# A change to a kernel

A Trainium2 kernel in raw Bass. Each change is traced through the code before it is run; then its result is given, and at the end why.

## The inputs

From the reference program:

~~~python
kernel_name = 'mk_macaron_d1_jaxref_r4_59a0f5'
~~~

The reference program's inputs, by name, type and shape:

~~~text
L0_attn_x: float32 [8, 1024, 256]
L0_attn_W: float32 [256, 256]
L0_attn_k_norm_w: float32 [16]
L0_attn_o_norm_w: float32 [256]
L0_attn_o_norm_b: float32 [256]
L0_attn_eta_raw: float32 [16]
L0_attn_lam_logit: float32 [16]
L0_ffn_wf: float32 [256, 256]
L0_ffn_uf: float32 [256, 256]
L0_ffn_bf: float32 [256]
L0_ffn_wi: float32 [256, 256]
L0_ffn_ui: float32 [256, 256]
L0_ffn_bi: float32 [256]
L0_ffn_wc: float32 [256, 256]
L0_ffn_uc: float32 [256, 256]
L0_ffn_bc: float32 [256]
L0_ffn_wo: float32 [256, 256]
L0_ffn_uo: float32 [256, 256]
L0_ffn_bo: float32 [256]
L0_ffn_in_c: float32 [256]
~~~

## The kernel

This version passes the check below. Parts that the changes do not touch are left out, as marked.

~~~python
from contextlib import ExitStack
import concourse.bass as bass
from concourse import mybir
F32 = mybir.dt.float32
I32 = mybir.dt.int32
ALU = mybir.AluOpType
ACT = mybir.ActivationFunctionType
AX = mybir.AxisListType
P = 128
B, L, D, H = 8, 1024, 256, 16
HD = D // H
KT = D // P
NB = L // P
C = 8
SUB = C // 2
CH = P // C
# ... lines 17 to 22 left out
ROW = EF_W + KG_W + P
WF, WI, WC, WO, WS, UF, UI, UC, UO = range(9)
class Link:
    def __init__(self, eng, sem, base):
        self.eng, self.sem, self.at = eng, sem, base
    def __call__(self, ins):
        ins.then_inc(self.sem, 1)
        self.at = self.at + 1
        return self.at
    def wait(self):
        self.eng.wait_ge(self.sem, self.at)
    def wait_pos(self):
        wait_pos(self.eng, self.sem, self.at)
RSQRT_OPS = 11
LN_OPS = RSQRT_OPS + 1
def rsqrt(eng, link, y, x, a, src, eps, scale, ops):
    for k in ops:
        if k == 0:
            ins = eng.tensor_scalar(x, src, scale, eps, ALU.mult, ALU.add)
        elif k == 1:
            ins = eng.tensor_scalar(y.bitcast(I32), x.bitcast(I32), -0.5, MAGIC, ALU.mult, ALU.add)
        elif k % 3 == 2:
            ins = eng.tensor_tensor(a, y, y, ALU.mult)
        elif k % 3 == 0:
            ins = eng.scalar_tensor_tensor(out=a, in0=a, scalar=-0.5, in1=x, op0=ALU.mult, op1=ALU.mult)
        else:
            ins = eng.scalar_tensor_tensor(out=y, in0=a, scalar=1.5, in1=y, op0=ALU.add, op1=ALU.mult)
# ... lines 50 to 52 left out
class LayerNorm:
    def __init__(self, stats, unread, name, sem):
# ... lines 55 to 57 left out
        self.summed, self.spread, self.means = (sem(f"{name}_{k}") for k in ("summed", "spread", "means"))
        self.found, self.applied = sem(f"{name}_found"), sem(f"{name}_applied")
    def sums(self, act, n, src, tiles):
        def mean(b):
            act.activation(self.unread[:, b % 2, :], src[:, b, :], ACT.Copy, scale=-1.0 / D,
                           accum_out=self.neg_mean[:, b:b + 1]).then_inc(self.summed, 1)
        def distance(b):
            act.wait_ge(self.summed, 8 * n + b + 1)
            wait_pos(act, self.spread, 8 * n + b - 1)
            act.activation(self.unread[:, 2 + b % 2, :], src[:, b, :], ACT.Square, bias=self.neg_mean[:, b:b + 1],
                           accum_out=self.total[:, b:b + 1]).then_inc(self.spread, 1)
# ... lines 69 to 76 left out
    def coefficients(self, dve, n, ops=range(LN_OPS)):
        link = Link(dve, self.found, n * LN_OPS + ops[0])
        if ops[0] == 0:
            dve.wait_ge(self.spread, 8 * (n + 1))
# ... lines 81 to 86 left out
    def coefficients_bn(self, dve, n, src, stats):
        link = Link(dve, self.bn_done, 16 * n)
# ... lines 89 to 95 left out
        link = Link(dve, self.found, n * LN_OPS)
        rsqrt(dve, link, self.rs, self.x, self.a, stats[:, :, 7], LN_EPS, 1.0, range(RSQRT_OPS))
        link.wait()
        link(dve.scalar_tensor_tensor(out=self.nm, in0=stats[:, :, 6], scalar=-1.0, in1=self.rs,
                                      op0=ALU.mult, op1=ALU.mult))
    def apply(self, act, n, dst, src, tiles):
        act.wait_ge(self.found, (n + 1) * LN_OPS)
        for b in tiles:
            act.activation(dst[:, b, :], src[:, b, :], ACT.Identity, bias=self.nm[:, b:b + 1],
                           scale=self.rs[:, b:b + 1]).then_inc(self.applied, 1)
class Block:
    def __init__(self, u, p):
        self.u, self.p, self.n = u, p, 2 * u + p
        self.fixed = isinstance(u, int)
        self.real = not self.fixed or 0 <= self.n < NB
        self.landed = 16 * (u + 1) if self.fixed else 16 * u + 16
    def ahead(self, d):
        q = (self.p + d) % 2
        return Block(self.u + (self.p + d - q) // 2, q)
    @property
    def reuses(self):
        return not self.fixed or self.n >= 2
def wait_pos(eng, sem, value):
    if not isinstance(value, int) or value > 0:
        eng.wait_ge(sem, value)
def build(nc, x, weights, cols, rows, lanes, out):
    ctx = ExitStack()
    with ctx:
        def sb(name, shape):
            return ctx.enter_context(nc.sbuf_tensor(name, shape, F32))[:]
        def sem(name):
            return ctx.enter_context(nc.semaphore(name))
        x1_d = nc.dram_tensor("x1_scratch", (NB, P, B, D), F32).ap()
        efk_d = nc.dram_tensor("efk_scratch", (NB, P, ROW), F32).ap()
        x_v = x.rearrange("b (n p) d -> n p b d", p=P)
# ... lines 131 to 141 left out
        dots = sb("dots", [P, CH, C, C])
# ... lines 143 to 145 left out
            return io[:, k * B * D:(k + 1) * B * D].rearrange("p (b d) -> p b d", b=B)
        xn, xt = rows_of(0), [rows_of(3), rows_of(4)]
        xnT = [io[:, k * B * D:(k + 1) * B * D].rearrange("p (k b c) -> p k b c", k=KT, b=B) for k in (1, 2)]
        gates = [sb(f"gates{q}", [P, 3, D]) for q in range(2)]
        cst = sb("cst", [P, D])
        fc = sb("fc", [P, D])
        ig = sb("ig", [P, D])
        cterm = sb("cterm", [P, D])
        hs = [sb(f"hs{j}", [P, 2, D]) for j in range(2)]
        stats_buf = [sb(f"ln_stats{k}", [P, 7, B]) for k in range(2)]
        unread = sb("ln_unread", [P, 4, D])
        bn_buf = sb("ln_bn", [P, B, 8])
        efk = [sb(f"efk{p}", [P, ROW]) for p in range(2)]
        area = sb("area", [P, 6 * B * D])
        prod_v = sb("prod_v", [P, (SUB - 1) * CH * 2 * HD])
        prod_g = sb("prod_g", [P, 2, SUB * CH * 2 * HD])
        sums = prod_v[:, 0:CH * 2 * HD].rearrange("p (n w) -> p n w", w=2 * HD)
        def part(n, w=B * D):
            return area[:, n * B * D:n * B * D + w]
        def ef_of(buf):
            return buf[:, 0:EF_W].rearrange("p (n i w) -> p n i w", i=C, w=2 * HD)
        def kg_of(buf):
            return buf[:, EF_W:EF_W + KG_W].rearrange("p (t d) -> p t d", d=HD)
        def alpha_of(buf):
            return buf[:, EF_W + KG_W:ROW]
        def diagonal(v, m):
            return v[:, :, m * C:m * C + (C - m - 1) * (C + 1) + 1:C + 1]
        ps = [ctx.enter_context(nc.psum_tensor(f"ps{k}", [P, 512], F32))[:] for k in range(8)]
        fi_b, g_b = ps[0:2], ps[2:4]
        w_in, v_in, id_z, id_d, cs, ca, cu, cb = (sem(f"set_{s}") for s in
                                                  ("w_in", "v_in", "id_zero", "ident", "vec", "act", "uc", "gc"))
        with nc.Block() as block:
            @block.sync
            def _(sp):
                sp.dma_start(colv[:], cols).then_inc(v_in, 16)
                sp.dma_start(lanev[:], lanes).then_inc(v_in, 16)
                sp.dma_start(rowv[:], rows.rearrange("(o r) d -> o r d", o=1).to_broadcast([P, 4, D])).then_inc(v_in, 16)
                for w in range(9):
                    sp.dma_start(wt[:, w], weights[w].rearrange("(k p) m -> p k m", p=P)).then_inc(w_in, 16)
            @block.gpsimd
            def _(pool):
                nc.gpsimd.memset(ident[:], 0.0).then_inc(id_z, 1)
                pool.wait_ge(id_z, 1)
                nc.gpsimd.affine_select(out=ident[:], in_=ident[:], compare_op=ALU.not_equal, fill=1.0, base=0,
                                        pattern=[[-1, P]], channel_multiplier=1).then_inc(id_d, 1)
            @block.scalar
            def _(act):
                act.wait_ge(v_in, 48)
                nc.scalar.activation(sc[:, 0:1], lanev[:, 0:1], ACT.Sigmoid).then_inc(ca, 1)
                nc.scalar.activation(sc[:, 1:2], lanev[:, 1:2], ACT.Tanh).then_inc(ca, 1)
            @block.tensor
            def _(pe):
                pe.wait_ge(w_in, 16 * 9)
                pe.wait_ge(v_in, 48)
                for g, u in enumerate((UF, UI, UC)):
                    for m in range(KT):
                        for k in range(KT):
                            mm = pe.matmul(ps[0][:, g * KT + m:g * KT + m + 1], wt[:, u, k, m * P:(m + 1) * P],
                                           colv[:, 3, k:k + 1], start=(k == 0), stop=(k == KT - 1))
                mm.then_inc(cu, 1)
            @block.vector
            def _(dve):
                link = Link(dve, cs, 0)
# ... lines 209 to 221 left out
                link(dve.memset(dots, 0.0))
# ... lines 223 to 236 left out
        class Ffn:
            def __init__(self, tag, tr_b, ct_b, h_b, freed):
                self.tr_b, self.ct_b, self.h_b, self.freed = tr_b, ct_b, h_b, freed
                self.ln = LayerNorm(stats_buf[0], unread, f"{tag}_ln", sem)
                self.tr_full, self.xnT_done = sem(f"{tag}_tr_full"), sem(f"{tag}_xnT_done")
                self.fi_full, self.fi_read = sem(f"{tag}_fi_full"), sem(f"{tag}_fi_read")
                self.g_full, self.g_read = sem(f"{tag}_g_full"), sem(f"{tag}_g_read")
                self.products, self.c_done = sem(f"{tag}_fc_ig"), sem(f"{tag}_c_done")
                self.ct_full, self.h_full = sem(f"{tag}_ct_full"), sem(f"{tag}_h_full")
                self.h_read, self.h_act, self.x_done = sem(f"{tag}_h_read"), sem(f"{tag}_h_act"), sem(f"{tag}_x_done")
# ... lines 247 to 257 left out
            def act_front(self, act, b, fills):
                for j in fills:
                    k, r = j // 2, j % 2
                    if j == 0 and b.reuses:
                        act.wait_ge(self.h_full, 4 * (b.n - 1))
# ... lines 263 to 265 left out
            def act_apply(self, act, b, tiles):
                if tiles[0] == 0:
                    wait_pos(act, self.tr_full, 4 * b.n)
                self.ln.apply(act, b.n, xn, xt[b.p], tiles)
# ... lines 270 to 336 left out
            def pe_h(self, pe, b, j, e):
                if e == 0:
                    if j == 0:
                        pe.wait_ge(self.fi_read, 8 * b.n + 8)
                    if j == 2:
                        if self.h_b[2] is self.tr_b[0]:
                            pe.wait_ge(self.xnT_done, 4 * (b.n + (2 if b.ahead(1).real else 1)))
                        else:
                            pe.wait_ge(self.g_read, 8 * b.n + 8)
                for k in range(KT):
                    mm = pe.matmul(self.h_b[j][:, e * D:(e + 1) * D], xnT[b.p][:, k, 2 * j + e, :], wt[:, WO, k, :],
                                   start=(e == 0 and k == 0), stop=(k == KT - 1), skip_group_check=True)
                if e == 1:
                    mm.then_inc(self.h_full, 1)
            def dve_cterm(self, dve, b):
                dve.wait_ge(self.ct_full, b.n + 1)
                dve.tensor_tensor(cterm, self.ct_b[:, 0:D], rowv[:, 0, :], ALU.add).then_inc(self.h_read, 1)
            def dve_h(self, dve, b, j):
                dve.wait_ge(self.h_full, 4 * b.n + j + 1)
                dve.wait_ge(self.h_read, 5 * b.n + 1)
                wait_pos(dve, self.x_done, 4 * b.n + j - 1)
                dve.tensor_tensor(hs[j % 2], self.h_b[j].rearrange("p (e d) -> p e d", e=2),
                                  cterm.unsqueeze(1).to_broadcast([P, 2, D]), ALU.add).then_inc(self.h_read, 1)
            def act_h(self, act, b, j):
                act.wait_ge(self.h_read, 5 * b.n + j + 2)
                act.activation(hs[j % 2], hs[j % 2], ACT.Tanh).then_inc(self.h_act, 1)
            def dve_x(self, dve, b, j):
                dve.wait_ge(self.h_act, 4 * b.n + j + 1)
                v = xt[b.p][:, 2 * j:2 * j + 2, :]
                dve.scalar_tensor_tensor(out=v, in0=hs[j % 2], scalar=0.5, in1=v,
                                         op0=ALU.mult, op1=ALU.add).then_inc(self.x_done, 1)
        def by_turns(name):
            return [sem(f"{name}{p}") for p in range(2)]
        ff = Ffn("f1", ps[4:6], g_b[0], [fi_b[0], fi_b[1], ps[4], ps[5]], (2, 3))
        pr_b = ps[6:8]
        x_in, x_out, e_out = by_turns("p1_x_in"), by_turns("p1_x_out"), by_turns("p1_e_out")
        ln2 = LayerNorm(stats_buf[1], None, "p1_ln2", sem)
        ln2.bn_done = sem("p1_ln2_bn")
        pr_full, pr_read, sq_done, ms_done = (sem(f"p1_{k}") for k in ("pr_full", "pr_read", "sq_done", "ms_done"))
        key_done, scaled, solved, prods_g, xb_done, squared = (
            sem(f"p1_{k}") for k in ("key_done", "scaled", "solved", "prods_g", "xb_done", "squared"))
        xn2 = part(0).rearrange("p (b d) -> p b d", b=B)
        xn2T = part(1).rearrange("p (k b c) -> p k b c", k=KT, b=B)
        kk = part(3)
        kl = [part(4).rearrange("p (t d) -> p t d", d=HD), part(5).rearrange("p (t d) -> p t d", d=HD)]
        ms = sb("ms", [P, 3, P])
        MS_OPS = 1 + RSQRT_OPS
        PR = 16
        ALPHA, DOTS, INNER = 2, C, 2 * (SUB - 1)
        ROWS = 2 * SUB
        SOLVE = ALPHA + DOTS + INNER + ROWS + INNER
        FILLS = C - 1 + SUB
        def by_head(v):
            return v.rearrange("p (g d) -> p g d", d=HD)
        def prep_dve(dve, b, slot):
            n = b.n
            if slot == 0:
                dve.wait_ge(ff.x_done, 4 * (n + 1))
                ln2.coefficients_bn(dve, n, xt[b.p], bn_buf)
            elif slot == 4:
                link = Link(dve, ms_done, n * MS_OPS)
                dve.wait_ge(sq_done, n + 1)
                link(dve.tensor_reduce(ms[:, 0, :], by_head(kk), AX.X, ALU.add))
            elif slot == 5:
                link = Link(dve, ms_done, n * MS_OPS + 1)
                link.wait()
                rsqrt(dve, link, ms[:, 0, :], ms[:, 1, :], ms[:, 2, :], ms[:, 0, :], RMS_EPS, 1.0 / HD, range(RSQRT_OPS))
        def prep_pool(pool, b, slot):
            n = b.n
            if slot == 1:
                pool.wait_ge(ln2.applied, 8 * (n + 1))
                pool.tensor_tensor(xt[b.p], xt[b.p], rowv[:, 2:3, :].to_broadcast([P, B, D]), ALU.add).then_inc(xb_done, 1)
            elif slot == 3:
                pool.wait_ge(pr_full, PR * n + 4)
                pool.wait_ge(sq_done, n + 1)
                pool.tensor_tensor(xn2, xn2, rowv[:, 3:4, :].to_broadcast([P, B, D]), ALU.mult).then_inc(key_done, 1)
            elif slot == 5:
                pool.wait_ge(ms_done, (n + 1) * MS_OPS)
                pool.wait_ge(key_done, 2 * n + 1)
                pool.tensor_tensor(by_head(kk), by_head(part(0)),
                                   ms[:, 0, :].unsqueeze(2).to_broadcast([P, P, HD]), ALU.mult).then_inc(key_done, 1)
        def prep_pe(pe, b, slot):
# ... lines 419 to 440 left out
            elif slot in (5, 7):
# ... lines 442 to 445 left out
                src, base = (part(2), 8) if slot == 5 else (kk, 12)
                v = src.rearrange("p (g d) -> p d g", d=HD)
                for j in range(4):
                    dst = empty(base + j)
# ... lines 450 to 452 left out
        def prep_act(act, b, slot):
# ... lines 454 to 457 left out
            if slot == 1:
                wait_pos(act, key_done, 2 * n)
                ln2.apply(act, n, xn2, xt[b.p], range(8))
# ... lines 461 to 470 left out
            elif slot == 5:
                if b.reuses:
                    act.wait_ge(e_out[b.p], b.ahead(-2).landed)
                f = efk[b.p][:, 0:EF_W].rearrange("p (t w) -> p w t", w=2 * HD)
                for j in range(4):
                    act.copy(f[:, HD + 4 * j:HD + 4 * j + 4, :],
                             full(8 + j).rearrange("p (d t) -> p d t", d=4)).then_inc(pr_read, 1)
            elif slot == 7:
                if b.reuses:
                    act.wait_ge(solved, SOLVE * (n - 1))
                    act.wait_ge(prods_g, FILLS * (n - 1))
                    act.wait_ge(scaled, 2 * C * (n - 1))
                k = kl[b.p].rearrange("p t d -> p d t")
                for j in range(4):
                    act.copy(k[:, 4 * j:4 * j + 4, :],
                             full(12 + j).rearrange("p (d t) -> p d t", d=4)).then_inc(pr_read, 1)
        def solve_act(act, b, piece):
            n, p = b.n, b.p
            k4 = kl[p].rearrange("p (n i) d -> p n i d", i=C)
            if piece == "square":
                act.wait_ge(pr_read, PR * (n + 1))
                act.activation(efk[p][:, EF_W:EF_W + KG_W], part(4 + p), ACT.Square).then_inc(squared, 1)
            elif piece[0] == "ef":
                i = piece[1]
                act.activation(ef_of(efk[p])[:, :, i, 0:HD], k4[:, :, i, :], ACT.Copy,
                               scale=lam_p[:, i:i + 1]).then_inc(scaled, 1)
# ... lines 497 to 503 stand in the diff
            v = prod_g[:, g % 2, :]
            if g < C - 1:
                v = v[:, 0:CH * (C - 1 - g) * HD].rearrange("p (n i d) -> p n i d", i=C - 1 - g, d=HD)
            else:
# ... lines 508 to 514 stand in the diff
            for g in fills:
                if g == 0:
                    pool.wait_ge(pr_read, PR * (n + 1))
                if g < 2:
                    wait_pos(pool, solved, drained(n - 1, FILLS - 2 + (FILLS + g) % 2))
                elif g == C - 1:
                    pool.wait_ge(solved, SOLVE * n + ALPHA + DOTS + INNER)
                else:
                    pool.wait_ge(solved, drained(n, g - 2))
                v, _ = fill(n, g)
                if g < C - 1:
                    m = g + 1
                    pool.tensor_tensor(v, k4[:, :, m:C, :], k4[:, :, 0:C - m, :], ALU.mult).then_inc(prods_g, 1)
                else:
                    i = SUB + g - (C - 1)
                    pool.tensor_tensor(v, ef_of(efk[p])[:, :, 0:SUB, :],
                                       dots[:, :, i, 0:SUB].unsqueeze(3).to_broadcast([P, CH, SUB, 2 * HD]),
                                       ALU.mult).then_inc(prods_g, 1)
        def solve_dve(dve, b, piece):
            n, p = b.n, b.p
# ... lines 535 to 544 stand in the diff
            elif piece[0] == "dots":
                m = piece[1]
                v, there = fill(n, m - 1)
# ... lines 548 to 554 stand in the diff
                link = Link(dve, solved, base + ALPHA + DOTS + half * (INNER + ROWS) + 2 * j)
                rows_i, at = SUB - 1 - j, SUB * half + j
                if (half, j) == (0, 0):
                    dve.wait_ge(scaled, 2 * C * n + C)
                link.wait()
                prod = prod_v[:, 0:rows_i * CH * 2 * HD].rearrange("p (n i w) -> p n i w", i=rows_i, w=2 * HD)
                link(dve.tensor_tensor(prod, ef[:, :, at:at + 1, :].to_broadcast([P, CH, rows_i, 2 * HD]),
                                       dots[:, :, at + 1:at + 1 + rows_i, at:at + 1].to_broadcast([P, CH, rows_i, 2 * HD]),
                                       ALU.mult))
                link.wait()
                v = ef[:, :, at + 1:at + 1 + rows_i, :]
                link(dve.tensor_tensor(v, v, prod, ALU.add))
            elif piece[0] == "row":
                i = piece[1]
                g = C - 1 + i - SUB
                link = Link(dve, solved, drained(n, g) - 1)
                link.wait()
                v, there = fill(n, g)
                dve.wait_ge(prods_g, there)
# ... lines 574 to 589 stand in the diff
            for b in blocks(2):
# ... lines 591 to 603 stand in the diff
            sp.wait_ge(scaled, 2 * C * (b.n + 1))
# ... lines 605 to 611 stand in the diff
                    if t == 0 and b.ahead(-1).real:
                        for j in (2, 3):
                            ff.dve_h(dve, b.ahead(-1), j)
                        for j in (2, 3):
                            ff.dve_x(dve, b.ahead(-1), j)
                    if b.ahead(-1).real:
# ... lines 618 to 641 stand in the diff
                for t in range(8):
                    if b.real:
                        ff.pe_step(pe, b, t)
                    if t == 0 and b.ahead(-1).real:
                        for j in (2, 3):
                            for e in range(2):
                                ff.pe_h(pe, b.ahead(-1), j, e)
                    if b.ahead(-1).real:
                        prep_pe(pe, b.ahead(-1), t)
                if b.real:
                    for e in range(2):
                        ff.pe_h(pe, b, 0, e)
                    ff.pe_cterm(pe, b)
                    for e in range(2):
                        ff.pe_h(pe, b, 1, e)
                    if b.ahead(1).real:
                        ff.pe_front(pe, b.ahead(1), range(4))
        def first_act(act):
            def norm(b, tiles):
                if tiles[0] == 0:
                    act.wait_ge(x_in[b.p], b.landed)
                ff.ln.sums(act, b.n, xt[b.p], tiles)
            norm(Block(0, 0), range(8))
            ff.act_apply(act, Block(0, 0), range(8))
            ff.act_front(act, Block(0, 0), range(4))
            for b in blocks(NB + 1):
                for t in range(8):
                    if b.real:
                        ff.act_step(act, b, t)
                    if t == 0 and b.ahead(-1).real:
                        for j in (2, 3):
                            ff.act_h(act, b.ahead(-1), j)
# ... lines 674 to 680 stand in the diff
                            norm(b.ahead(1), range(4 * (t - 4), 4 * (t - 4) + 4))
                        if t == 7:
                            ff.act_apply(act, b.ahead(1), range(8))
                if b.real:
                    if b.ahead(1).real:
                        ff.act_front(act, b.ahead(1), range(4))
                    for j in (0, 1):
                        ff.act_h(act, b, j)
# ... lines 689 to 696 stand in the diff
            if b.fixed and b.n == 0:
                return e0_in, 16
            return e_in[1 - b.p], b.ahead(-1).landed
        ln3 = LayerNorm(stats_buf[1], prod_g[:, 0, 0:4 * D].rearrange("p (k d) -> p k d", d=D), "p2_ln", sem)
        p_done, r_done, f_done, v_raw, v_done, s_kept, s_full, y_done = (
            sem(f"p2_{k}") for k in ("p_done", "r_done", "f_done", "v_raw", "v_done", "s_kept", "s_full", "y_done"))
        yt_full, yt_read, post_done = (sem(f"p2_{k}") for k in ("yt_full", "yt_read", "post_done"))
        PW = C * HD * (HD + 1)
        prods = area[:, 0:PW].rearrange("p (j v d) -> p j v d", j=C, d=HD + 1)
        at = PW
        vout = [area[:, at + h * C * P:at + (h + 1) * C * P].rearrange("p (j c) -> p j c", j=C) for h in range(2)]
        at += 2 * C * P
        kept = [area[:, at + h * P:at + (h + 1) * P] for h in range(2)]
        at += 2 * P
        wrow = [area[:, at + p * KG_W:at + (p + 1) * KG_W] for p in range(2)]
        wb = [w.rearrange("p (n j v) -> p n j v", j=C, v=HD) for w in wrow]
        at += 2 * KG_W
        ytok = area[:, at:at + B * D]
        yb = ytok.rearrange("p (b d) -> p b d", b=B)
        SLOTS = 4 * CH
        STEP = 7
        H0 = 8 * STEP
        A_LAG, D_LAG = (0, 1), 2
        def steps_of(j):
            return slice(SUB * j, SUB * (j + 1))
        def delta_dve(dve, b, ch, h, j):
            c, cols_h = CH * b.n + ch, slice(VH * h, VH * (h + 1))
            if j == 0:
                if (ch, h) == (0, 0):
                    dve.wait_ge(*lanes_in(b))
                    if b.fixed and b.n == 1:
                        dve.wait_ge(scaled, 2 * C * (NB - 1))
                dve.wait_ge(s_full, 2 * c + h + 1)
                dve.tensor_tensor(prods[:, :, cols_h, 0:HD],
                                  st_b[h][:, 0:P].rearrange("p (v d) -> p v d", d=HD).unsqueeze(1).to_broadcast([P, C, VH, HD]),
                                  ef_of(lane_buf(b))[:, ch, :, 0:HD].unsqueeze(2).to_broadcast([P, C, VH, HD]), ALU.mult) \
# ... lines 733 to 737 left out
        def delta_pool(pool, b, ch, h, j):
            c = CH * b.n + ch
            kg = kg_of(lane_buf(b)).rearrange("p (n i) d -> p n i d", i=C)[:, ch]
            pool.wait_ge(r_done, 4 * c + 2 * h + j + 1)
            pool.tensor_tensor(vout[h][:, steps_of(j), :].rearrange("p j (v d) -> p j v d", d=HD),
                               kg[:, steps_of(j), :].unsqueeze(2).to_broadcast([P, SUB, VH, HD]),
                               wb[b.p][:, ch, steps_of(j), VH * h:VH * (h + 1)].unsqueeze(3).to_broadcast([P, SUB, VH, HD]),
# ... lines 745 to 749 left out
        def copy_f(act, b, ch, h):
            c, cols_h = CH * b.n + ch, slice(VH * h, VH * (h + 1))
            if (ch, h) == (0, 0):
                act.wait_ge(*lanes_in(b))
                if b.fixed and b.n == 0:
                    act.wait_ge(pr_full, PR * NB)
                if b.reuses:
                    act.wait_ge(yt_full, 4 * (b.n - 1))
            wait_pos(act, r_done, 4 * (c - 1) + 2 * h + 2)
            act.copy(prods[:, :, cols_h, HD:HD + 1].rearrange("p j v o -> p j (v o)"),
                     ef_of(lane_buf(b))[:, ch, :, HD + VH * h:HD + VH * (h + 1)]).then_inc(f_done, 1)
        def delta_act(act, b, ch, h, j):
            c = CH * b.n + ch
            if j == 0:
                act.wait_ge(p_done, 2 * c + h + 1)
                act.activation(kept[h], st_b[h][:, 0:P], ACT.Copy, scale=lam_p[:, C - 1:C]).then_inc(s_kept, 1)
# ... lines 766 to 769 left out
                elif b.ahead(1).real:
                    copy_f(act, b.ahead(1), 0, 0)
        def delta_pe(pe, b, ch, h, j):
            c = CH * b.n + ch
            if j == 0:
                pe.wait_ge(s_kept, 2 * c + h + 1)
                pe.wait_ge(v_raw, 2 * c + h + 1)
                for i in range(1, SUB):
                    pe.matmul(st_b[h][:, 0:P], ident, vout[h][:, i, :], start=(i == 1), stop=False)
            else:
                pe.wait_ge(v_done, 4 * c + 2 * h + 1)
                for i in range(SUB, C):
# ... lines 782 to 784 left out
        def post_dve(dve, b, s):
            if s in (0, 1):
# ... lines 787 to 791 left out
                dve.tensor_tensor(v, v, alpha_of(lane_buf(b))[:, rows_s].unsqueeze(2).to_broadcast([P, P // 2, HD]), ALU.mult) \
# ... lines 793 to 796 left out
        def post_pool(pool, b, s):
# ... lines 798 to 802 left out
            if 36 <= s < 44:
                r = s - 36
                if r == 0:
                    pool.wait_ge(x1_in[p], b.landed)
                pool.wait_ge(post_done, 16 * n + r + 1)
                pool.tensor_tensor(xt[p][:, r, :], xt[p][:, r, :], yb[:, r, :], ALU.add).then_inc(post_done, 1)
        def post_pe(pe, b, s):
            if s in (3, 5, 8, 11):
                j = (3, 5, 8, 11).index(s)
                if j == 0:
                    pe.wait_ge(y_done, 2 * (b.n + 1))
                    if b.fixed and b.n == 0:
                        pe.wait_ge(pr_read, PR * NB)
# ... lines 816 to 823 left out
        def post_act(act, b, s):
            if s in (4, 6, 9, 12):
                j = (4, 6, 9, 12).index(s)
                wait_pos(act, post_done, 16 * b.n)
                if b.fixed and b.n == 0:
                    act.wait_ge(solved, SOLVE * NB)
# ... lines 830 to 838 left out
            if 37 <= s < 45:
                act.wait_ge(post_done, 16 * b.n + 8 + (s - 37) + 1)
                if b.fixed and b.n == 0:
                    act.wait_ge(ff.ln.spread, 8 * NB)
                fg.ln.sums(act, b.n, xt[b.p], range(s - 37, s - 36))
# ... lines 844 to 847 left out
        def ffn_pe(pe, b, s):
            if s < H0:
                t, k = s // STEP, s % STEP
                if b.fixed and (b.n, s) == (0, 0):
                    pe.wait_ge(ff.h_read, 5 * NB)
                    pe.wait_ge(ff.g_read, 8 * NB)
# ... lines 854 to 859 left out
        def ffn_act(act, b, s):
            if b.fixed and (b.n, s) == (0, 0):
                act.wait_ge(ff.c_done, 8 * NB)
# ... lines 863 to 867 left out
        def ffn_dve(dve, b, s):
            if b.fixed and (b.n, s) == (0, 0):
                dve.wait_ge(ff.x_done, 4 * NB)
                dve.wait_ge(ff.ct_full, NB)
            if STEP <= s - D_LAG <= H0 and (s - D_LAG) % STEP == 0:
                fg.dve_step(dve, b, (s - D_LAG) // STEP - 1)
            if s == H0 + 4:
                fg.dve_cterm(dve, b)
                fg.dve_h(dve, b, 0)
            if s == H0 + 5:
                fg.dve_h(dve, b, 1)
            if s == H0 + 6:
                fg.dve_x(dve, b, 0)
                fg.dve_h(dve, b, 2)
        def rest_act(act, b, s):
            if s == 1:
                fg.act_h(act, b, 3)
        def rest_dve(dve, b, s):
            if s == 0:
                fg.dve_x(dve, b, 1)
                fg.dve_h(dve, b, 3)
            if s in (1, 2):
                fg.dve_x(dve, b, s + 1)
        def slots(eng, delta, post, ffn, rest=None, solve=None):
            for b in blocks(NB + 3):
                for s in range(SLOTS):
# ... lines 894 to 931 stand in the diff
                store_lanes(sp, LAST)
                sp.wait_ge(e_out[1], 16 * (NB // 2))
                sp.dma_start(efk[1], efk_d[2]).then_inc(e_in[1], 16)
                sp.wait_ge(y_done, 2)
                sp.dma_start(xt[0], x1_d[0]).then_inc(x1_in[0], 16)
                for b in blocks(NB + 3)[2:]:
                    nxt, left = b.ahead(1), b.ahead(-3)
                    if nxt.real:
                        sp.wait_ge(y_done, 2 * b.n)
                        sp.dma_start(lane_buf(nxt), efk_d[nxt.n]).then_inc(lanes_in(nxt)[0], 16)
                    if left.real:
                        sp.wait_ge(fg.x_done, 4 * (left.n + 1))
                        sp.dma_start(out_v[left.n], xt[left.p]).then_inc(o_out[left.p], 16)
                        if left.ahead(2).real:
                            sp.wait_ge(o_out[left.p], left.landed)
                            sp.dma_start(xt[left.p], x1_d[left.n + 2]).then_inc(x1_in[left.p], 16)
                for p in range(2):
                    sp.wait_ge(o_out[p], 16 * (NB // 2))
            @block.vector
            def _(dve):
                first_dve(dve)
                dve.wait_ge(ff.h_read, 5 * NB)
                for h in range(2):
                    dve.memset(st_b[h][:, 0:P], 0.0).then_inc(s_full, 1)
                slots(dve, delta_dve, post_dve, ffn_dve, rest_dve, "dve")
# ... lines 957 to 961 left out
            def _(act):
                first_act(act)
                copy_f(act, Block(0, 0), 0, 0)
# ... lines 965 to 993 left out
~~~

## The check

Each version is built for the chip and then run in the instruction-level simulator with its race detector on. The run must end, and the outputs must be finite and agree with the reference within bounds. A version can fail by a data race, a semaphore race, a deadlock, NaN or inf, wrong values, a read of memory that it has not written, or a refusal by the build. The simulator fills memory that was never written with NaN and refuses most reads of bytes that still belong to an earlier tile.

## Change 1, to the kernel above

~~~diff
--- before.py
+++ after.py
@@ -497,7 +497,7 @@
             elif piece[0] == "kg":
                 i = piece[1]
                 if i == 0:
-                    act.wait_ge(solved, SOLVE * n + 1)
+                    act.wait_ge(solved, SOLVE * n + DOTS + 1)
                 act.activation(kg_of(efk[p]).rearrange("p (n i) d -> p n i d", i=C)[:, :, i, :], k4[:, :, i, :],
                                ACT.Copy, scale=gk[:, i:i + 1]).then_inc(scaled, 1)
         def fill(n, g):
@@ -508,7 +508,7 @@
                 v = v.rearrange("p (n j w) -> p n j w", j=SUB, w=2 * HD)
             return v, FILLS * n + g + 1
         def drained(n, g):
-            return SOLVE * n + (ALPHA + g + 1 if g < C - 1 else ALPHA + DOTS + INNER + 2 * (g - C + 1) + 1)
+            return SOLVE * n + (g + 1 if g < C - 1 else DOTS + ALPHA + INNER + 2 * (g - C + 1) + 1)
         def solve_pool(pool, b, fills):
             n, p = b.n, b.p
             k4 = kl[p].rearrange("p (n i) d -> p n i d", i=C)
@@ -535,10 +535,8 @@
             ef = ef_of(efk[p])
             base = n * SOLVE
             if piece == "alpha":
-                link = Link(dve, solved, base)
+                link = Link(dve, solved, base + DOTS)
                 dve.wait_ge(squared, n + 1)
-                if b.reuses:
-                    dve.wait_ge(e_out[p], b.ahead(-2).landed)
                 link(dve.tensor_reduce(alpha_of(efk[p]), kg_of(efk[p]), AX.X, ALU.add))
                 link.wait()
                 link(dve.tensor_scalar(alpha_of(efk[p]), alpha_of(efk[p]), gl[:, 0:1], 1.0, ALU.mult, ALU.add))
@@ -548,7 +546,7 @@
                 dve.wait_ge(prods_g, there)
                 dve.tensor_reduce(diagonal(dots.rearrange("p n i j -> p n (i j)"), m), v, AX.X, ALU.add).then_inc(solved, 1)
             elif piece == "scale":
-                dve.wait_ge(solved, base + ALPHA + C - 1)
+                dve.wait_ge(solved, base + C - 1)
                 dve.tensor_tensor(dots, dots, glt[:].unsqueeze(1).to_broadcast([P, CH, C, C]), ALU.mult).then_inc(solved, 1)
             elif piece[0] == "inner":
                 _, half, j = piece
@@ -574,16 +572,18 @@
                 link(dve.tensor_reduce(sums, v.rearrange("p n j w -> p n w j"), AX.X, ALU.add))
                 link.wait()
                 link(dve.tensor_tensor(ef[:, :, i, :], ef[:, :, i, :], sums, ALU.add))
-        POOL_FILLS = {0: (0, 1), 1: (2, 3), 2: (4, 5, 6), 4: (7,), 5: (8,), 6: (9, 10)}
-        ACT_PIECES = {0: ["square"] + [("ef", i) for i in range(C)], 3: [("kg", i) for i in range(C)]}
-        DVE_PIECES = {1: [(3, ("inner", 1, 0)), (3, ("inner", 1, 1))],
-                      2: [(3, ("inner", 1, 2)), (2, "alpha"), (2, ("dots", 1))],
-                      3: [(2, ("dots", m)) for m in range(2, 7)],
-                      4: [(2, ("dots", 7)), (2, "scale"), (2, ("inner", 0, 0))],
+        e0_in = sem("p2_e0_in")
+        LAST = Block(NB // 2 - 1, 1)
+        POOL_FILLS = {0: (0, 1), 1: (2,), 2: (3, 4), 3: (5, 6), 6: (7, 8), 7: (9, 10)}
+        ACT_PIECES = {0: ["square"] + [("ef", i) for i in range(C)], 6: [("kg", i) for i in range(C)]}
+        DVE_PIECES = {1: [(3, ("inner", 1, 1)), (3, ("inner", 1, 2)), (2, ("dots", 1))],
+                      2: [(2, ("dots", m)) for m in (2, 3, 4)],
+                      3: [(2, ("dots", m)) for m in (5, 6, 7)] + [(2, "scale"), (2, "alpha")],
+                      4: [(2, ("inner", 0, 0))],
                       5: [(2, ("inner", 0, 1)), (2, ("inner", 0, 2))],
                       6: [(2, ("row", SUB))],
                       7: [(2, ("row", SUB + 1)), (2, ("row", SUB + 2))],
-                      8: [(2, ("row", SUB + 3))]}
+                      8: [(2, ("row", SUB + 3)), (2, ("inner", 1, 0))]}
         def blocks(count):
             return [Block(i // 2, i % 2) for i in range(count)]
         def first_sp(sp):
@@ -591,13 +591,18 @@
                 sp.dma_start(xt[b.p], x_v[b.n]).then_inc(x_in[b.p], 16)
             for b in blocks(NB + 1):
                 solved_b, freed = b.ahead(-2), b.ahead(-1)
+                if not b.real:
+                    sp.wait_ge(x_out[0], 16 * (NB // 2))
+                    sp.wait_ge(e_out[0], 16)
+                    sp.wait_ge(ff.h_full, 4 * NB)
+                    sp.dma_start(lane_buf(Block(0, 0)), efk_d[0]).then_inc(e0_in, 16)
                 if freed.real:
                     sp.wait_ge(xb_done, freed.n + 1)
                     sp.dma_start(x1_d[freed.n], xt[freed.p]).then_inc(x_out[freed.p], 16)
                     if freed.ahead(2).real:
                         sp.wait_ge(x_out[freed.p], freed.landed)
                         sp.dma_start(xt[freed.p], x_v[freed.n + 2]).then_inc(x_in[freed.p], 16)
-                if solved_b.real:
+                if solved_b.real and b.real:
                     store_lanes(sp, solved_b)
         def store_lanes(sp, b):
             sp.wait_ge(solved, SOLVE * (b.n + 1))
@@ -605,7 +610,7 @@
             sp.dma_start(efk_d[b.n], efk[b.p]).then_inc(e_out[b.p], 16)
         def first_dve(dve):
             ff.ln.coefficients(dve, 0)
-            for b in blocks(NB + 1):
+            for b in blocks(NB):
                 for t in range(9):
                     if t < 8 and b.real:
                         ff.dve_step(dve, b, t)
@@ -618,24 +623,40 @@
                         prep_dve(dve, b.ahead(-1), t)
                     if b.real and b.ahead(1).real and t == 6:
                         ff.ln.coefficients(dve, b.n + 1)
+                    if t == 8:
+                        ff.dve_cterm(dve, b)
+                        for j in (0, 1):
+                            ff.dve_h(dve, b, j)
+                        for j in (0, 1):
+                            ff.dve_x(dve, b, j)
                     for behind, piece in DVE_PIECES.get(t, ()):
                         if b.ahead(-behind).real:
                             solve_dve(dve, b.ahead(-behind), piece)
-                if b.real:
-                    ff.dve_cterm(dve, b)
-                    for j in (0, 1):
-                        ff.dve_h(dve, b, j)
-                    for j in (0, 1):
-                        ff.dve_x(dve, b, j)
-            for j in range(SUB - 1):
-                solve_dve(dve, Block(NB // 2 - 1, 0), ("inner", 1, j))
+            for j in (2, 3):
+                ff.dve_h(dve, LAST, j)
+            for j in (2, 3):
+                ff.dve_x(dve, LAST, j)
+            prep_dve(dve, LAST, 0)
+            for j in (1, 2):
+                solve_dve(dve, LAST.ahead(-2), ("inner", 1, j))
+            solve_dve(dve, LAST.ahead(-1), ("dots", 1))
+            prep_dve(dve, LAST, 4)
+            prep_dve(dve, LAST, 5)
+            for piece in [("dots", m) for m in range(2, C)] + ["scale", "alpha"] + [("inner", 0, j) for j in range(SUB - 1)]:
+                solve_dve(dve, LAST.ahead(-1), piece)
         def first_pool(pool):
-            for b in blocks(NB + 1):
+            for b in blocks(NB):
                 for t in range(8):
                     if b.ahead(-1).real:
                         prep_pool(pool, b.ahead(-1), t)
                     if b.ahead(-2).real:
                         solve_pool(pool, b.ahead(-2), POOL_FILLS.get(t, ()))
+            solve_pool(pool, LAST.ahead(-1), (0, 1))
+            prep_pool(pool, LAST, 1)
+            prep_pool(pool, LAST, 3)
+            solve_pool(pool, LAST.ahead(-1), (2,))
+            prep_pool(pool, LAST, 5)
+            solve_pool(pool, LAST.ahead(-1), range(3, C - 1))
         def first_pe(pe):
             ff.pe_front(pe, Block(0, 0), range(4))
             for b in blocks(NB + 1):
@@ -674,7 +695,7 @@
                     if b.ahead(-1).real:
                         prep_act(act, b.ahead(-1), t)
                     if b.ahead(-2).real:
-                        for piece in ACT_PIECES.get(t, ()):
+                        for piece in ACT_PIECES.get(t, ()) if b.real or t == 0 else ():
                             solve_act(act, b.ahead(-2), piece)
                     if b.real and b.ahead(1).real:
                         if t in (4, 5):
@@ -689,8 +710,6 @@
         st_b, py_b = ps[4:6], ps[7]
         fg = Ffn("f2", [ps[6]], py_b, [fi_b[0], fi_b[1], g_b[0], g_b[1]], (4, 5))
         e_in, x1_in, o_out = by_turns("p2_e_in"), by_turns("p2_x1_in"), by_turns("p2_out")
-        e0_in = sem("p2_e0_in")
-        LAST = Block(NB // 2 - 1, 1)
         def lane_buf(b):
             return io[:, 0:ROW] if b.fixed and b.n == 0 else efk[1 - b.p]
         def lanes_in(b):
@@ -894,38 +913,41 @@
                     if b.real:
                         delta(eng, b, s // 4, (s // 2) % 2, s % 2)
                     if solve and b.n == 0:
-                        for piece in LAST_PIECES[solve].get(s, ()):
+                        for behind, piece in LAST_PIECES[solve].get(s, ()):
                             if solve == "dve":
-                                solve_dve(eng, LAST, piece)
+                                solve_dve(eng, LAST.ahead(-behind), piece)
                             elif solve == "act":
-                                solve_act(eng, LAST, piece)
+                                solve_act(eng, LAST.ahead(-behind), piece)
                             else:
-                                solve_pool(eng, LAST, (piece,))
+                                solve_pool(eng, LAST.ahead(-behind), (piece,))
                     if rest and b.ahead(-3).real:
                         rest(eng, b.ahead(-3), s)
                     if post and b.ahead(-1).real:
                         post(eng, b.ahead(-1), s)
                     if ffn and b.ahead(-2).real:
                         ffn(eng, b.ahead(-2), s)
+        def spread(pieces, at, step):
+            return {at + step * k: [v] for k, v in enumerate(pieces)}
         LAST_PIECES = {
-            "act": {0: ["square"]} | {1 + i: [("ef", i)] for i in range(C)} | {10 + i: [("kg", i)] for i in range(C)},
-            "pool": {4 * g: (g,) for g in range(FILLS)},
-            "dve": {2: ["alpha"]} | {4 * m + 1: [("dots", m)] for m in range(1, C - 1)} |
-                   {26: [("dots", C - 1), "scale"], 27: [("inner", 0, 0)], 28: [("inner", 0, 1)],
-                    29: [("inner", 0, 2)]} |
-                   {33 + 4 * k: [("row", SUB + k)] for k in range(SUB)} |
-                   {47 + 2 * j: [("inner", 1, j)] for j in range(SUB - 1)},
+            "act": {0: [(1, ("kg", i)) for i in range(C)], 4: [(0, "square")]} |
+                   spread([(0, ("ef", i)) for i in range(C)], 5, 1) |
+                   spread([(0, ("kg", i)) for i in range(C)], 36, 1),
+            "pool": spread([(1, g) for g in range(C - 1, FILLS)] + [(0, g) for g in range(FILLS)], 0, 3),
+            "dve": spread([(1, ("row", SUB + k)) for k in range(SUB)], 3, 3) |
+                   spread([(0, ("dots", m)) for m in range(1, C - 1)], 15, 3) |
+                   {13: [(1, ("inner", 1, 0))], 14: [(1, ("inner", 1, 1))], 16: [(1, ("inner", 1, 2))],
+                    33: [(0, ("dots", C - 1)), (0, "scale")], 34: [(0, "alpha")],
+                    35: [(0, ("inner", 0, 0))], 36: [(0, ("inner", 0, 1))], 37: [(0, ("inner", 0, 2))]} |
+                   spread([(0, ("row", SUB + k)) for k in range(SUB)], 40, 3) |
+                   spread([(0, ("inner", 1, j)) for j in range(SUB - 1)], 51, 2),
         }
         with nc.Block() as block:
             @block.sync
             def _(sp):
                 first_sp(sp)
-                sp.wait_ge(x_out[0], 16 * (NB // 2))
-                sp.wait_ge(e_out[0], 16)
-                sp.wait_ge(ff.h_full, 4 * NB)
-                sp.dma_start(lane_buf(Block(0, 0)), efk_d[0]).then_inc(e0_in, 16)
                 sp.wait_ge(x_out[1], 16 * (NB // 2))
                 sp.dma_start(xt[1], x1_d[1]).then_inc(x1_in[1], 16)
+                store_lanes(sp, LAST.ahead(-1))
                 sp.wait_ge(e_out[0], 16 * (NB // 2))
                 sp.wait_ge(e_out[1], 16)
                 sp.dma_start(efk[0], efk_d[1]).then_inc(e_in[0], 16)
~~~

### Trace

**1. The hunks, in order.**
- "kg": wait on `solved` becomes `SOLVE * n + DOTS + 1`.
- `drained`: dots counts lose ALPHA. The row counts keep their total.
- "alpha": `Link` base becomes `base + DOTS`, and the `e_out[p]` wait is removed.
- "scale": wait becomes `base + C - 1`.
- Piece tables: POOL_FILLS, ACT_PIECES and DVE_PIECES get new slots. `e0_in` and `LAST` move up.
- `first_sp`: the load of lane block 0 into `io` moves into trip 8. Block 6's lane store leaves the loop.
- `first_dve` and `first_pool`: NB trips, then an explicit tail.
- `first_act`: in trip 8 only t == 0 pieces run.
- `slots` and LAST_PIECES: entries become (behind, piece), so block 6's end and all of block 7 run in the second phase.
- `sync`: `store_lanes(sp, LAST.ahead(-1))` is added after the x1 load.

**2. Counts within one block.** With C=8 and SUB=4: ALPHA=2, DOTS=8, INNER=6, ROWS=8, SOLVE=30. The new layout is dots 1..7 as +1..+7, scale +8, alpha +9 and +10, inner half 0 +11..+16, rows +17..+24, inner half 1 +25..+30. Scale waits +7, which is the seven dots. `kg` waits +9, the alpha reduce that reads the squares `kg` overwrites. Inner (0,0) starts with a wait for `base + ALPHA + DOTS` = +10. Row SUB has `drained(n, 7) - 1` = +16. These agree, provided DVE issues `solved` increments in exactly this order, block after block.

**3. Removed `e_out` wait.** Can alpha overwrite `efk[p]` while block n-2's store still reads it? Alpha waits `squared` at n+1. The square is issued on ACT after prep slot 5 of block n, which has `act.wait_ge(e_out[b.p], b.ahead(-2).landed)`. The order carries through `squared`, so the removal is safe.

**4. A middle trip.** In trip 5, DVE at t=1 runs inner (1,1) and (1,2) of block 2, then dots 1 of block 3. Block 2's inner (1,0) ran at t=8 of trip 4. Counts for block 2: (1,0) gives 86, (1,1) gives 88, (1,2) gives 90, then dots 1 of block 3 gives 91. The order matches. Inner (1,2)'s second instruction waits for its first, so its read of `dots` is over before dots 1 writes there.

Pool: fill 2 at t=1 waits dots 1, fills 3 and 4 at t=2 wait dots 2 and 3, fills 5 and 6 at t=3 wait dots 4 and 5. Fill 7 at t=6 waits +16, made by DVE at t=5. Fill 9 waits +17 and fill 10 waits +19, both made by t=7. No cycle shows. The act lines that raise `sq_done` are left out.

**5. Loop tails.** SP in trip 7 waits for block 5's `solved` 180. The DVE tail issues block 5's inner (1,1) and (1,2) after `prep_dve(dve, LAST, 0)`, which itself waits only for ACT and its own queue. Pool's tail runs fills 0 and 1 of block 6, prep 1 and 3, fill 2 after dots 1, prep 5 after `ms_done`, then fills 3..6. DVE issues dots 1, prep 4, prep 5, then dots 2..7. Each wait has an earlier producer, so no deadlock here. The tail ends with inner half 0 of block 6, so `solved` stands at 180+16=196.

**6. Moved io load.** `lane_buf(Block(0, 0))` spans ROW = 4096+2048+128 = 6272 columns (EF_W and KG_W from their views), over xn, xnT and 128 columns of `xt[0]`. The waits `x_out[0]` at 64 and `ff.h_full` at 32 cover block 6's stored `xt[0]` and the last `pe_h` reads. All their producers precede, without needing SP past these waits. This closes.

**7. Late reads of kl[0].** Block 6's kg pieces now read `part(4)`, columns 8192..10239 of `area`, in the second phase. `wrow[1]` covers 6528..8575. Its first user is block 1, and `delta_dve` has `dve.wait_ge(scaled, 2 * C * (NB - 1))` = 112, which includes block 6's eight kg pieces. `ytok` is guarded in `post_act` by `SOLVE * NB`. Closed as far as the printed lines show.

**8. The second-phase DVE table, by slot, for b.n == 0.** Block 6 rows fall at 3, 6, 9, 12. The explicit entries are `13: [(1, ("inner", 1, 0))], 14: [(1, ("inner", 1, 1))], 16: [(1, ("inner", 1, 2))]`. `spread([(0, ("dots", m)) for m in range(1, C - 1)], 15, 3)` gives dots 1 at 15, dots 2 at 18, up to dots 6 at 30. So dots 1 of block 7 stands at slot 15, between inner (1,1) and inner (1,2) of block 6. Does this break step 2's condition?

Can dots 1 run there? It waits `prods_g` 78, pool fill 0 of block 7. Pool's spread has four block 6 fills at 0, 3, 6, 9 and this fill at 12. It waits `drained(6, 10)` = 203, reached by row 7 at slot 12. So it runs.

`solved`: rows end at 204, inner (1,0) at 206, inner (1,1) at 208. Dots 1 raises it to 209. Inner (1,2) has base 180+10+14+4 = 208; its first wait passes. Its first instruction writes `prod_v`, and `link.at` becomes 209. The second `link.wait()` asks for 209, already supplied by dots 1. The second instruction, `tensor_tensor(v, v, prod, ALU.add)`, therefore does not wait for the write of `prod_v`. The Trainium skill (VectorE page) states that the drain does not make a same-engine read-after-write safe. The read of `prod_v` is unordered with its write.

**9. The store.** `store_lanes(sp, LAST.ahead(-1))` waits `solved` 210. With dots 1 counted, 210 is reached when inner (1,2)'s first instruction completes. The second then raises it to 211 while writing `ef[:, :, 7, :]` in `efk[0]`, which the DMA is reading. `scaled` at 112 comes from ACT and does not order this write. A second race, across engines.

**10. The data too.** `diagonal(v, 1)` covers flat 8, 17, ..., 62: entries (1,0) to (7,6). Inner (1,2) has at=6 and rows_i=1, so it reads `dots[:, :, 7:8, 6:7]`, which is entry (7,6). Dots 1 of block 7 has been issued to overwrite it, unscaled. Nor does the 208 wait make the read wait for that write. Block 6's last row would be wrong even with ideal timing.

**11. The rest.** After inner (1,2) the total is 211, as block 7's counts expect. Pool fill 2 of block 7 waits 211. Block 7: scale at 33, alpha 34, inner half 0 at 35..37, rows from 40, half 1 at 51, 53, 55, below 64 slots. No further fault found.

**12. Weighing.** No deadlock appears on the printed lines. The out-of-order dots 1 at slot 15 leaves unordered accesses on `prod_v` and between the store and `efk[0]`, whatever the schedule. Wrong values lie behind them, but only show in outputs at the end. Only DVE raises `solved`, so the missing order is seen on memory. The forecast is a data race reported in the second phase, near block 6's inner (1,2).

Verdict before the run: it fails with a data race (chance of passing: 4 in 100).

### Result

The version failed with a data race.

~~~text
RaceCondition: Single-core race (core 0)
READ(prod_v) without proper synchronization with prior op WRITE(prod_v) which is DVE instruction #961, but this READ is only synchronized with DVE instructions through #959.
Prior Instruction I-2175 : DVE TensorTensor wait:S[p1_solved]>=208 out=[dt.float32@prod_v_set:[[1536, 128], [1, 512]]] in=[dt.float32@efk0_set+192:[[6272, 128], [256, 16], [1, 32]], dt.float32@dots_set+62:[[1024, 128], [64, 16], [0, 32]]] op=AluOpType.mult  update:S[p1_solved]++1
Current Instruction I-2177 : DVE TensorTensor wait:S[p1_solved]>=209 out=[dt.float32@efk0_set+224:[[6272, 128], [256, 16], [1, 32]]] in=[dt.float32@efk0_set+224:[[6272, 128], [256, 16], [1, 32]], dt.float32@prod_v_set:[[1536, 128], [1, 512]]] op=AluOpType.add  update:S[p1_solved]++1
~~~

## Trying a fix

Step 8 found it: I-2175 is block 6's inner (1,2) multiply at 208, and I-2177 is its add, whose wait for 209 block 7's dots 1 at slot 15 satisfies. The repair must issue inner (1,2) before dots 1; slot 14 keeps every other piece's slot.

~~~diff
--- before.py
+++ after.py
@@ -936,5 +936,5 @@
             "dve": spread([(1, ("row", SUB + k)) for k in range(SUB)], 3, 3) |
                    spread([(0, ("dots", m)) for m in range(1, C - 1)], 15, 3) |
-                   {13: [(1, ("inner", 1, 0))], 14: [(1, ("inner", 1, 1))], 16: [(1, ("inner", 1, 2))],
+                   {13: [(1, ("inner", 1, 0))], 14: [(1, ("inner", 1, 1)), (1, ("inner", 1, 2))],
                     33: [(0, ("dots", C - 1)), (0, "scale")], 34: [(0, "alpha")],
                     35: [(0, ("inner", 0, 0))], 36: [(0, ("inner", 0, 1))], 37: [(0, ("inner", 0, 2))]} |
~~~

Inner (1,2) now raises `solved` to 209 and 210, and dots 1 raises it to 211. That restores the add's wait, the lane store's wait for 210 and the read of `dots` entry (7,6). No dictionary key collides. The remaining risk is a hidden second-phase fault: Pool's fill 7 of block 7 at slot 33 waits for DVE's slot 37, and some delta lines are left out. A pass is likely. Chance of passing: 88 in 100.

The patched version passed the check.

The run confirms that issuing inner (1,2) ahead of dots 1 clears the check and that the Pool wait at slot 33 does not deadlock; the patched version was not run on a chip. It cures the fault: the counts regain one meaning each, with no wait added. Both block 6 pieces now share slot 14, and the rest of the change stays. The printed tables show no other place to mend.

## Why change 1 failed

A wait for at least a count orders a reader behind its producer only if no other increment can supply that count first. This comes from `Link`, whose base and steps take for granted that DVE raises `solved` in one fixed order. Before the change, block 6's inner half 1 was issued at the end of `first_dve`, and the second phase solved block 7 alone, so the two could not interleave.

A chip would be harmed. Dots 1 is issued first and overwrites entry (7,6), unscaled, which inner (1,2) then reads. The Trainium skill's VectorE page also says that the DRAIN does not make a same-engine read-after-write safe. The wrong values were not run.

The trace in hindsight. Step 8 decided it: its counts and its second `link.wait()` match the printed pair. The early store of step 9 and the overwritten `dots` entry of step 10 follow from the code, but the message does not name them and they were not run. The patched version has neither: its inner (1,2) stands at slot 14 and its first dots at 15, so 210 again means that block 6 is finished. Step 4 left `sq_done` open because the raising lines are left out, and step 7 limited itself to printed lines; the patched version met no deadlock or race there in the simulator.

To carry over. When pieces that share one counting semaphore are rescheduled by a slot table, expand the table into the issued order and check that each piece's base equals the count before it; a piece slipped between two others meets the next one's inner wait early.
